# A change to a kernel

A Trainium2 kernel in raw Bass. Each change is traced through the code before it is run; then its result is given, and at the end why.

## The inputs

From the reference program:

~~~python
kernel_name = 'mk_lm_tower_d2_tok_ids256_r4_f3cadc'
~~~

The reference program's inputs, by name, type and shape:

~~~text
x: int32 [32, 512]
L0_tok_emb_table: float32 [25001, 64]
L0_tok_geo_table: float32 [25001, 64]
L0_tok_visit_table: float32 [25001, 24]
L0_tok_w_item: float32 [64, 64]
L0_tok_b_item: float32 [64]
L0_tok_w_geo: float32 [64, 64]
L0_tok_b_geo: float32 [64]
L0_tok_w_visit: float32 [24, 64]
L0_tok_b_visit: float32 [64]
L0_tok_w_fuse: float32 [192, 64]
L0_tok_b_fuse: float32 [64]
L0_tok_ln_gamma: float32 [64]
L0_tok_ln_beta: float32 [64]
L0_attn_ln1_g: float32 [64]
L0_attn_ln1_b: float32 [64]
L0_attn_mln_g: float32 [64]
L0_attn_mln_b: float32 [64]
L0_attn_w_in: float32 [64, 256]
L0_attn_conv_w: float32 [4, 128]
L0_attn_conv_b: float32 [128]
L0_attn_w_xproj: float32 [128, 100]
L0_attn_w_dt: float32 [4, 128]
L0_attn_b_dt: float32 [128]
L0_attn_A_log: float32 [128, 48]
L0_attn_D: float32 [128]
L0_attn_w_out: float32 [128, 64]
L0_attn_ln2_g: float32 [64]
L0_attn_ln2_b: float32 [64]
L0_attn_fc1_w: float32 [64, 128]
L0_attn_bn1_s: float32 [128]
L0_attn_bn1_b: float32 [128]
L0_attn_Wr: float32 [128, 128]
L0_attn_Wi: float32 [128, 128]
L0_attn_rb: float32 [128]
L0_attn_ib: float32 [128]
L0_attn_fc2_w: float32 [128, 64]
L0_attn_bn2_s: float32 [64]
L0_attn_bn2_b: float32 [64]
L0_ffn_sW1: float32 [64, 64]
L0_ffn_sb1: float32 [64]
L0_ffn_sW2: float32 [64, 128]
L0_ffn_sb2: float32 [128]
L0_ffn_sW3: float32 [128, 64]
L0_ffn_sb3: float32 [64]
L0_ffn_eW1: float32 [4, 64, 128]
L0_ffn_eb1: float32 [4, 128]
L0_ffn_eW2: float32 [4, 128, 64]
L0_ffn_eb2: float32 [4, 64]
L0_ffn_eW3: float32 [4, 64, 64]
L0_ffn_eb3: float32 [4, 64]
L0_ffn_gW: float32 [64, 4]
L0_ffn_gb: float32 [4]
L1_attn_edge_index: int32 [2, 16384]
L1_attn_edge_attr: float32 [16384, 3]
L1_attn_Wq: float32 [64, 64]
L1_attn_bq: float32 [64]
L1_attn_Wk: float32 [64, 64]
L1_attn_bk: float32 [64]
L1_attn_Wv: float32 [64, 64]
L1_attn_bv: float32 [64]
L1_attn_Wo: float32 [64, 64]
L1_attn_bo: float32 [64]
L1_attn_We: float32 [3, 8]
L1_attn_be: float32 [8]
L1_ffn_router_w: float32 [8, 64]
L1_ffn_w1: float32 [8, 64, 64]
L1_ffn_b1: float32 [8, 64]
L1_ffn_w2: float32 [8, 64, 64]
L1_ffn_b2: float32 [8, 64]
~~~

## The kernel

This version passes the check below. Parts that the changes do not touch are left out, as marked.

~~~python
from contextlib import ExitStack
import concourse.bass as bass
from concourse import mybir
F32 = mybir.dt.float32
BF16 = mybir.dt.bfloat16
I32 = mybir.dt.int32
ALU = mybir.AluOpType
ACT = mybir.ActivationFunctionType
AX = mybir.AxisListType
P = 128
SEQS, L, D = 32, 512, 64
C = L // P
G = SEQS * C
# ... lines 14 to 16 left out
DIN, DST, DTR = 128, 48, 4
CONV = 4
FD = 128
HEADS, HD = 8, 8
# ... lines 21 to 23 left out
ds = bass.ds
class Count:
    def __init__(self, base=0):
        self.base, self.n = base, 0
    def up(self):
        self.n += 1
        return 1
    @property
    def value(self):
        return self.base + self.n
def past(n):
    return n + 1
# ... lines 36 to 41 left out
def renew(nc):
    with nc.Block() as block:
        @block.sync
        def _(sp):
            numbers = sorted(nc.released_uncleared_semaphores)
            sp.sem_clear(range(numbers[0], numbers[-1] + 1))
def rows3(tile, g0, n):
    return tile[:, ds(g0, n), :]
def layer_norm(nc, name, src, dst, eps, gamma=None, beta=None):
    W = 16
    steps = G // W
    with ExitStack() as ctx:
# ... lines 54 to 61 left out
        spread = ctx.enter_context(nc.semaphore(f"{name}_spread"))
# ... lines 63 to 107 left out
def load(nc, name, pairs, gpsimd_pairs=()):
    with ExitStack() as ctx:
        landed = ctx.enter_context(nc.semaphore(f"{name}_landed"))
        block = ctx.enter_context(nc.Block())
        @block.sync
        def _(sp):
            for dst, src in pairs[::2]:
                sp.dma_start(dst, src).then_inc(landed, 16)
            sp.wait_ge(landed, 16 * len(pairs))
        @block.scalar
        def _(act):
            for dst, src in pairs[1::2]:
                act.dma_start(dst, src).then_inc(landed, 16)
# ... lines 121 to 126 left out
class Slots:
    def __init__(self, unroll, first, start, stop, last, count=SEQS):
        self.unroll, self.first, self.start, self.last, self.count = unroll, first, start, last, count
        self.turns = (stop - start) // unroll
    def run(self, eng, slot):
        for k in range(self.first, self.start):
            slot(0, k)
        with eng.Fori(0, self.turns) as i:
            for k in range(self.start, self.start + self.unroll):
                slot(i, k)
        for k in range(self.start + self.turns * self.unroll, self.last):
            slot(0, k)
    def live(self, i, k):
        return not isinstance(i, int) or 0 <= k < self.count
    def before(self, i, k):
        return max(0, min(k, self.count)) if isinstance(i, int) else i * self.unroll + k
    def through(self, i, k):
        return self.before(i, k + 1)
    def round_of(self, i, k):
        return i + k // self.unroll
def wait(eng, sem, n):
    if not isinstance(n, int) or n > 0:
        eng.wait_ge(sem, past(n))
def embed(nc, w, H):
    with ExitStack() as ctx:
# ... lines 152 to 165 left out
        at = [sb(f"at{p}", [P, C], I32) for p in range(2)]
# ... lines 167 to 192 left out
        with ExitStack() as run:
            sems = []
            def sem(name):
                sems.append(run.enter_context(nc.semaphore(name)))
                return sems[-1]
# ... lines 198 to 206 left out
            projected, gelus, fused, stored = sem("projected"), sem("gelus"), sem("fused"), sem("stored")
            landed = [sem(f"edge_landed{p}") for p in range(2)]
            fix_step, matched, shrunk = sem("edge_fix_step"), sem("edge_matched"), sem("edge_shrunk")
            arm(nc, sems)
# ... lines 211 to 214 left out
            def _(pool):
                def slot(i, k):
                    if live(i, k + 1):
# ... lines 218 to 220 left out
                        nc.gpsimd.tensor_copy(at[p][:], rows_at[:, ds(before(i, k + 1) * C, C)]).then_inc(at_ready, 1)
# ... lines 222 to 231 left out
            def _(pe):
                def slot(i, k):
                    p, q = k % 2, (k + 1) % 2
                    if live(i, k):
# ... lines 236 to 240 left out
                        nc.tensor.matmul(ps_vh[:], w_visit[:], visitT[p][:], start=True, stop=True).then_inc(projected, 1)
                    if live(i, k + 1):
                        pe.wait_ge(gathered[q], pipe.round_of(i, k + 1) * (16 * C) + 16 * C)
                        pe.sem_inc(passed, 1)
                        for c in range(C):
                            nc.tensor.transpose(ps_pair[:, c * P:(c + 1) * P], rows[q][:, c, 0:P], w["ident"][:])
                        for c in range(C):
                            last = nc.tensor.transpose(ps_visit[:, c * P:(c + 1) * P], rows[q][:, c, P:ROW],
                                                       w["ident"][:])
# ... lines 250 to 262 left out
            def _(vec):
                def search(i, k):
                    n, p = before(i, k), k % 2
                    wait(vec, landed[p], (pipe.round_of(i, k) + 1) * 16)
# ... lines 267 to 269 left out
                    vec.tensor_tensor(fixed[:], target[p][:], wrapped[:], ALU.add).then_inc(fix_step, 1)
# ... lines 271 to 276 left out
                    vec.tensor_reduce(w["last_of"][:, ds(n * C, C)], match[:], AX.X, ALU.max).then_inc(shrunk, 1)
                def slot(i, k):
                    if live(i, k + 1):
                        q = (k + 1) % 2
                        wait(vec, turned, through(i, k + 1))
                        wait(vec, projected, before(i, k))
# ... lines 283 to 290 left out
            def _(act):
                def slot(i, k):
                    p, q = k % 2, (k + 1) % 2
                    if live(i, k):
                        wait(act, projected, through(i, k))
                        wait(act, fused, before(i, k - 1))
                        nc.scalar.activation(pair_h[p][:], ps_ph[:], ACT.Gelu, bias=b_pair[:])
                        nc.scalar.activation(visit_h[p][0:D, :], ps_vh[:], ACT.Gelu, bias=b_visit[:]).then_inc(gelus, 1)
                    if live(i, k + 1):
                        wait(act, turned, through(i, k + 1))
                        nc.scalar.activation(visitT[q][:], ps_visit[:], ACT.Copy).then_inc(visit_copied, 1)
                    if live(i, k - 1):
                        wait(act, fused, through(i, k - 1))
                        act.sem_inc(passed, 1)
                        nc.scalar.activation(rows3(H, before(i, k - 1) * C, C), ps_fuse[:], ACT.Gelu).then_inc(stored, 1)
                pipe.run(act, slot)
            @block.sync
            def _(sp):
                def slot(i, k):
                    if live(i, k + 1):
# ... lines 311 to 313 left out
                        edges = ds(before(i, k + 1) * EDGE_STEP, EDGE_STEP)
# ... lines 315 to 317 left out
        layer_norm(nc, "tok_ln", H, H, 1e-5, gamma, beta)
        with ExitStack() as run:
# ... lines 320 to 322 left out
            def _(vec):
                W = 16
                with vec.Fori(0, G // W) as k:
                    vec.tensor_tensor(rows3(H, k * W, W), rows3(H, k * W, W),
                                      keep[:, ds(k * W, W)].unsqueeze(2).to_broadcast([P, W, D]),
                                      ALU.mult).then_inc(masked, 1)
                    vec.wait_ge(masked, k * 2 + 1)
                    vec.tensor_tensor(rows3(H, k * W, W), rows3(H, k * W, W), rows3(emb, k * W, W),
                                      ALU.add).then_inc(masked, 1)
def move(nc, name, dst, src):
    with ExitStack() as ctx:
        moved = ctx.enter_context(nc.semaphore(f"{name}_moved"))
        block = ctx.enter_context(nc.Block())
        @block.sync
        def _(sp):
            sp.dma_start(dst, src).then_inc(moved, 16)
            sp.wait_ge(moved, 16)
# ... lines 340 to 346 left out
def mamba_inputs(nc, w, H, X, scr):
    with ExitStack() as ctx:
# ... lines 349 to 352 left out
        w_in = sb("pre_w_in", [D, 2 * DIN])
        w_bc = sb("pre_w_bc", [DIN, 2 * DST])
        w_dtin = sb("pre_w_dtin", [DIN, DTR])
        w_dt = sb("pre_w_dt", [DTR, DIN])
        taps = sb("pre_taps", [DIN, CONV])
        conv_b = sb("pre_conv_b", [DIN, 1])
        dt_b = sb("pre_dt_b", [DIN, 1])
        load(nc, "pre_w", [
            (norms[0][:], spread_row(w["L0_attn_ln1_g"])), (norms[1][:], spread_row(w["L0_attn_ln1_b"])),
            (norms[2][:], spread_row(w["L0_attn_mln_g"])), (norms[3][:], spread_row(w["L0_attn_mln_b"])),
            (w_in[:], w["L0_attn_w_in"]), (w_bc[:], w["L0_attn_w_xproj"][:, DTR:]),
            (w_dtin[:], w["L0_attn_w_xproj"][:, 0:DTR]), (w_dt[:], w["L0_attn_w_dt"]),
            (taps[:], w["conv_taps"]), (conv_b[:], column(w["L0_attn_conv_b"])),
            (dt_b[:], column(w["L0_attn_b_dt"]))])
        layer_norm(nc, "ln_x", H, X, 1e-5)
        layer_norm(nc, "ln_1", X, T, 1e-3, norms[0], norms[1])
        layer_norm(nc, "ln_2", T, T, 1e-3, norms[2], norms[3])
        s = Stage(nc, ctx, "pre")
        cur = s.two("cur", [P, C, D])
        mT = s.one("mT", [D, L])
        conv = s.one("conv", [DIN, L])
        u, gate, delta = s.two("u", [DIN, L]), s.two("gate", [DIN, L]), s.two("delta", [DIN, L])
        parts = s.two("parts", [2 * DST, 3, L], BF16)
# ... lines 376 to 382 stand in the diff
        gated, u_ready, xdbl, dt_copied = (s.counter(n) for n in ("gated", "u_ready", "xdbl", "dt_copied"))
# ... lines 384 to 396 stand in the diff
                if live(i, k + 1):
                    wait(pool, turned, before(i, k))
                    nc.gpsimd.tensor_copy(cur[(k + 1) % 2][:], rows3(T, before(i, k + 1) * C, C)).then_inc(cur_ready, 1)
            pipe.run(pool, slot)
        @block.tensor
# ... lines 402 to 432 stand in the diff
            def convolve(i, k):
                wait(vec, projected, through(i, k))
                wait(vec, u_ready, before(i, k))
                step = Count(before(i, k) * (CONV - 1))
                xm = ps_xm[k % 2]
                vec.tensor_scalar(conv[:], xm[:], taps[:, CONV - 1:CONV], None, ALU.mult).then_inc(tap_done, step.up())
                for tap in range(CONV - 2, -1, -1):
                    lag = CONV - 1 - tap
                    wait(vec, tap_done, step.value)
                    done = vec.scalar_tensor_tensor(conv[:, lag:], xm[:, 0:L - lag], taps[:, tap:tap + 1],
                                                    conv[:, lag:], ALU.mult, ALU.add)
                    if tap:
                        done.then_inc(tap_done, step.up())
# ... lines 446 to 451 stand in the diff
                    nc.vector.tensor_copy(mT[:], ps_m[:]).then_inc(m_copied, 1)
                if live(i, k):
# ... lines 454 to 527 stand in the diff
AHEAD = 8
LOG_EPS = -27.631021115928547
def selective_scan(nc, w, X, scr):
    with ExitStack() as ctx:
        s = Stage(nc, ctx, "scan")
        GROUP = 3
        RING = 2 * GROUP
        A = s.one("A", [DIN, DST])
        skip, w_out = s.one("skip", [DIN, 1]), s.one("w_out", [DIN, D])
        sel_f = s.one("sel_f", [3 * NR, NR, P])
        sel = s.one("sel", [3 * NR, NR, P], BF16)
        ones, bias = s.one("ones", [P, L]), s.one("bias", [P, 1])
        load(nc, "scan_w", [(A[:], w["L0_attn_A_log"]), (skip[:], column(w["L0_attn_D"])),
                            (w_out[:], w["L0_attn_w_out"]), (sel_f[:], w["scan_select"])])
        pair_shape = [DIN, 2, L]
        delta, u, gate = s.two("delta", pair_shape), s.two("u", pair_shape), s.one("gate", pair_shape)
        bc = s.two("bc", [3 * NR, 2 * ROUNDS, 2, L], BF16)
        du, after = s.two("du", pair_shape), s.two("after", pair_shape)
# ... lines 546 to 550 left out
        ps_b = s.banks("ps_b", pair_shape)
        ps_c, ps_y = s.bank("ps_c", pair_shape), s.bank("ps_y", pair_shape)
        ps_o = ps_c[:, 0, :].rearrange("p (g d) -> p g d", d=D)
        passed, a_step, loaded, gate_in = (s.counter(n) for n in ("passed", "a_step", "loaded", "gate_in"))
# ... lines 555 to 557 left out
        y_taken, y_gated, projected, added = (s.counter(n) for n in ("y_taken", "y_gated", "projected", "added"))
        block = s.block()
        pipe = Slots(2, -1, 1, PAIRS - 1, PAIRS + 1, PAIRS)
        live, before, through = pipe.live, pipe.before, pipe.through
# ... lines 562 to 569 left out
        def _(sp):
            def slot(i, k):
                if live(i, k + 1):
# ... lines 573 to 576 left out
                    sp.dma_start(delta[p][:], scr["delta"][:, ds(pair * 2, 2), :]).then_inc(loaded, 16)
                    sp.dma_start(u[p][:], scr["u"][:, ds(pair * 2, 2), :]).then_inc(loaded, 16)
                    for part in range(3):
                        for half in range(2):
                            src = scr["bc"][half * DST:(half + 1) * DST, part, ds(pair * 2, 2), :]
                            sp.dma_start(bc[p][part * NR:(part + 1) * NR, half * ROUNDS:(half + 1) * ROUNDS],
                                         src.rearrange("(j r) s t -> r j (s t)", r=NR)
                                         .rearrange("r j (s t) -> r j s t", s=2)).then_inc(loaded, 16)
                if live(i, k):
                    wait(sp, y_gated, before(i, k))
                    sp.sem_inc(passed, 1)
                    sp.dma_start(gate[:], scr["gate"][:, ds(before(i, k) * 2, 2), :]).then_inc(gate_in, 16)
            pipe.run(sp, slot)
        @block.tensor
        def _(pe):
            def spread(dst, p, r, j, half):
                for s in range(2):
                    last = nc.tensor.matmul(dst[:, s, :], sel[:, r, :], bc[p][:, ds(half * ROUNDS + j, 1), s, :],
                                            start=True, stop=True)
                return last
            def output(i, k):
# ... lines 598 to 601 left out
                last.then_inc(projected, 1)
            def slot(i, k):
# ... lines 604 to 612 left out
                def y_item(r, j, first=False, final=False):
                    pe.wait_ge(weighted, done(item(i, k, j, r)))
                    for s in range(2):
                        last = nc.tensor.matmul(ps_y[:, s, :], w["ident"][:], ch[r % 2][:, s, :],
# ... lines 617 to 659 left out
        def _(act):
            def slot(i, k):
                if live(i, k):
                    act.wait_ge(loaded, past(through(i, k) * (16 * LOADS)))
                    act.wait_ge(prepared, past(through(i, k) * 3))
                    with act.Fori(0, ROUNDS) as j:
                        for r0 in range(0, NR, GROUP):
                            for r in range(r0, r0 + GROUP):
# ... lines 668 to 670 left out
                                nc.scalar.activation(decay[r % RING][:, :, 1:], delta[k % 2][:, :, 1:], ACT.Exp,
                                                     scale=A[:, ds(j * NR + r, 1)]).then_inc(decayed, 1)
                            for r in range(r0, r0 + GROUP):
# ... lines 674 to 676 left out
                                nc.scalar.activation(guard[r % RING][:], after[k % 2][:], ACT.Sigmoid,
                                                     scale=A[:, ds(j * NR + r, 1)], bias=bias[:]).then_inc(guarded, 1)
            act.sem_inc(decayed, AHEAD)
            act.sem_inc(guarded, AHEAD)
            nc.scalar.activation(A[:], A[:], ACT.Exp).then_inc(a_step, 1)
# ... lines 682 to 684 left out
        def _(pool):
# ... lines 686 to 691 left out
            def gate_output(i, k):
                wait(pool, y_taken, through(i, k))
                wait(pool, gate_in, through(i, k) * 16)
                nc.gpsimd.tensor_tensor(y[:], y[:], gate[:], ALU.mult).then_inc(y_gated, 1)
# ... lines 696 to 709 left out
        def _(vec):
            def prepare(i, k):
# ... lines 712 to 715 left out
                for s in range(2):
                    vec.tensor_tensor_scan(after[p][:, s, L - 2::-1], ones[:, 0:L - 1], delta[p][:, s, L - 1:0:-1],
                                           0.0, ALU.mult, ALU.add).then_inc(prepared, 1)
                vec.tensor_tensor(du[p][:], delta[p][:], u[p][:], ALU.mult).then_inc(prepared, 1)
            def take_y(i, k):
                vec.wait_ge(summed, done(through(i, k) * DST - 1))
                wait(vec, projected, before(i, k))
                vec.scalar_tensor_tensor(y[:], u[k % 2][:], skip[:], ps_y[:], ALU.mult, ALU.add).then_inc(y_taken, 1)
            def add_output(i, k):
                wait(vec, projected, through(i, k))
                pair = before(i, k)
                vec.tensor_tensor(rows3(X, pair * (2 * C), 2 * C), rows3(X, pair * (2 * C), 2 * C), ps_o,
                                  ALU.add).then_inc(added, 1)
            def slot(i, k):
# ... lines 730 to 732 left out
                def scan(r, j):
# ... lines 734 to 737 left out
                    vec.tensor_tensor_scan(h[r % 2][:].rearrange("p s t -> p (s t)"),
                                           decay[r % RING][:].rearrange("p s t -> p (s t)"),
                                           ps_b[r % 2][:].rearrange("p s t -> p (s t)"),
                                           0.0, ALU.mult, ALU.add).then_inc(scanned, 1)
# ... lines 742 to 802 left out
class Stage:
    def __init__(self, nc, ctx, name):
        self.nc, self.ctx, self.name, self.sems = nc, ctx, name, []
# ... lines 806 to 809 left out
    def bank(self, name, shape, dt=F32):
        return self.ctx.enter_context(self.nc.psum_tensor(f"{self.name}_{name}", shape, dt))
    def banks(self, name, shape, dt=F32):
        return [self.bank(f"{name}{p}", shape, dt) for p in range(2)]
    def counter(self, name):
        self.sems.append(self.ctx.enter_context(self.nc.semaphore(f"{self.name}_{name}")))
        return self.sems[-1]
    def counters(self, name):
        return [self.counter(f"{name}{p}") for p in range(2)]
# ... lines 819 to 821 left out
def fourier_mixer(nc, w, H):
    with ExitStack() as ctx:
# ... lines 824 to 857 left out
        cur = s.two("cur", [P, C, D])
        ps_a, ps_b = s.banks("ps_a", [P, L]), s.banks("ps_b", [P, L])
        ps_c, ps_d = s.banks("ps_c", [P, C, FD]), s.banks("ps_d", [P, L])
        passed, ready = s.counter("passed"), s.counter("ready")
# ... lines 862 to 882 left out
                        last = nc.tensor.transpose(ps_a[p][0:D, c * P:(c + 1) * P], cur[p][:, c, :], w["ident"][:])
# ... lines 884 to 961 left out
def router(nc, w, name, T, xT, route_w, experts):
    with ExitStack() as ctx:
        s = Stage(nc, ctx, f"{name}_route")
        logits = route_w["logits"]
        cur = s.two("cur", [P, C, D])
# ... lines 967 to 969 left out
        passed, ready = s.counter("passed"), s.counter("ready")
        cur_ready, turned = s.counters("cur_ready"), s.counters("turned")
        kept, copied = s.counters("kept"), s.counters("copied")
        scored, saved = s.counters("scored"), s.counters("saved")
# ... lines 974 to 989 left out
                        last = nc.tensor.transpose(ps_t[p][:, c * P:(c + 1) * P], cur[p][:, c, :], w["ident"][:])
# ... lines 991 to 1092 left out
GATE_ROWS = 2 * PART_ROW + E1
def gate_parts(nc, name, comb, parts, experts, ones):
    with ExitStack() as ctx:
        rest = ctx.enter_context(nc.sbuf_tensor(f"{name}_rest", [P, G, experts], F32))
        step = ctx.enter_context(nc.semaphore(f"{name}_step"))
# ... lines 1098 to 1113 left out
def expert_ffn(nc, w, H):
    with ExitStack() as outer:
# ... lines 1116 to 1127 left out
        with ExitStack() as ctx:
# ... lines 1129 to 1153 left out
            cur = s.two("cur", [P, C, GATE_ROWS])
# ... lines 1155 to 1170 left out
            passed, ready = s.counter("passed"), s.counter("ready")
# ... lines 1172 to 1174 left out
            spread, gated = s.counter("spread"), s.counter("gated")
# ... lines 1176 to 1190 left out
            def _(pe):
                def layer_1(i, k, n):
                    items = (n,) if n == E0 else (n, n + 1)
# ... lines 1194 to 1197 left out
                    for n in items:
                        up = slice(D, P) if n % 2 else slice(0, D)
# ... lines 1200 to 1225 left out
                        last = nc.tensor.transpose(ps_t[:, c * P:(c + 1) * P], cur[k % 2][:, c, :], w["ident"][:])
# ... lines 1227 to 1277 left out
            def _(act):
                def act_1(i, k, n):
                    wait(act, first, before(i, k) * N1 + n + 1)
                    if n == E0:
                        to, bias = s1[k % 2][:], sb1[:]
                    else:
                        to, bias = h1[n % 2][n // 2][:], eb1[:, n:n + 1]
                    m = D if n == E0 else P
                    nc.scalar.activation(to, ps_1[(k * N1 + n) % 2][0:m, :], ACT.Relu, bias=bias).then_inc(first_act, 1)
                def act_2(i, k, n):
# ... lines 1288 to 1290 left out
                    to, bias = (h2[n][k % 2], eb2[:, n:n + 1]) if n < 2 else (s2[k % 2], sb2[:])
# ... lines 1292 to 1309 left out
            def _(vec):
                def gate(i, k, q):
# ... lines 1312 to 1329 left out
def edge_bias(nc, w, bias_scr):
    with ExitStack() as ctx:
# ... lines 1332 to 1334 left out
        last, found = s.one("last", [P, C]), s.one("found", [P, C])
        at = s.one("at", [P, C], I32)
        attr = s.one("attr", [P, C, 3])
        we, be = s.one("we", [P, 3, HEADS]), s.one("be", [P, HEADS])
        value, term = s.one("value", [P, HEADS, C]), s.one("term", [P, HEADS, C])
        parts, rest = s.one("parts", [HEADS * C, 3, P], BF16), s.one("rest", [HEADS * C, P])
# ... lines 1341 to 1346 left out
        turned, high, rest_ready, mid = s.counter("turned"), s.counter("high"), s.counter("rest_ready"), s.counter("mid")
# ... lines 1348 to 1393 left out
            nc.tensor.transpose(ps_v[:], value[:].rearrange("p h c -> p (h c)"), w["ident"][:]).then_inc(turned, 1)
# ... lines 1395 to 1400 left out
PARTS = 3
# ... lines 1402 to 1406 left out
def edge_attention(nc, w, H):
# ... lines 1408 to 1417 left out
    with ExitStack() as ctx:
# ... lines 1419 to 1447 left out
        cur = s.one("cur", [P, C, D])
        parts, rest = s.one("parts", [P, PARTS, L], BF16), s.one("rest", [P, L])
# ... lines 1450 to 1459 left out
        ps_m = s.bank("ps_m", [P, L])
        passed, ready = s.counter("passed"), s.counter("ready")
# ... lines 1462 to 1478 left out
        pipe = Slots(UNROLL, -1, 4, SEQS - 2, SEQS + 4)
        live, before, through, round_of = pipe.live, pipe.before, pipe.through, pipe.round_of
# ... lines 1481 to 1553 left out
                    last = nc.tensor.transpose(ps_m[:, c * P:(c + 1) * P], o_rows[quad][:, c * P:(c + 1) * P], w["ident"][:])
# ... lines 1555 to 1572 left out
                            last = nc.tensor.transpose(ps_m[0:D, c * P:(c + 1) * P], cur[:, c, :], w["ident"][:])
# ... lines 1574 to 1583 left out
                        nc.tensor.transpose(ps_m[0:ROWS, 0:P], peaks[(k - 1) % UNROLL][:], w["ident"][:]).then_inc(pk_done, 1)
# ... lines 1585 to 1618 left out
        def _(act):
# ... lines 1620 to 1623 left out
            def slot(i, k):
                for step in range(STEPS):
# ... lines 1626 to 1637 left out
                    if live(i, k - 2):
# ... lines 1639 to 1643 left out
                        nc.scalar.activation(probs[quad][:, h, c:c + 2, :], ps_col[n % 2][:], ACT.Exp).then_inc(powered, 1)
                    if step == 5 and live(i, k + 1):
                        wait(act, qk_rest, through(i, k + 1))
                        nc.scalar.activation(parts[:, 1, :], rest[:], ACT.Copy).then_inc(qk_mid, 1)
                    if step == 7 and live(i, k - 1):
                        wait(act, pk_rest, through(i, k - 1))
                        nc.scalar.activation(peak_parts[:, 1, :], peak_rest[:], ACT.Copy).then_inc(pk_mid, 1)
            pipe.run(act, slot)
        @block.vector
        def _(vec):
            def normalise(i, k, quad):
# ... lines 1655 to 1661 left out
                vec.tensor_tensor(o_norm[:, :, quad, :].rearrange("p c (h x) -> p c h x", x=HD), o[:, :, :, 0:HD],
                                  share[:].unsqueeze(3).to_broadcast([P, C, QUAD, HD]), ALU.mult).then_inc(normed, 1)
            def slot(i, k):
                for step in range(STEPS):
# ... lines 1666 to 1672 left out
                    if step == 0 and live(i, k - 4):
                        wait(vec, out_done, through(i, k - 4))
                        g0 = before(i, k - 4) * C
                        vec.tensor_tensor(rows3(H, g0, C), rows3(H, g0, C),
                                          ps_m[:, 0:C * D].rearrange("p (c d) -> p c d", d=D), ALU.add).then_inc(added, 1)
                    if step == 2 and live(i, k + 1):
                        wait(vec, turned, through(i, k + 1))
                        wait(vec, v_done, before(i, k + 1))
                        nc.vector.tensor_copy(xT[0:D, :], ps_m[0:D, :]).then_inc(x_copied, 1)
                    if step == 4 and live(i, k + 1):
                        wait(vec, qk_high, through(i, k + 1))
                        wait(vec, qk_low, before(i, k + 1))
                        vec.tensor_tensor(rest[:], ps_m[:], parts[:, 0, :], ALU.subtract).then_inc(qk_rest, 1)
                    if step == 6 and live(i, k + 1):
                        wait(vec, qk_mid, through(i, k + 1))
                        vec.tensor_tensor(parts[:, 2, :], rest[:], parts[:, 1, :], ALU.subtract).then_inc(qk_low, 1)
# ... lines 1689 to 1707 left out
                    if step == 14 and live(i, k - 3):
                        wait(vec, n_turned, through(i, k - 3))
                        wait(vec, out_done, before(i, k - 3))
                        nc.vector.tensor_copy(oT[0:D, :], ps_m[0:D, :]).then_inc(n_copied, 1)
            vec.tensor_scalar(wqk[:, 0:D], wqk[:, 0:D], HD ** -0.5, None, ALU.mult).then_inc(ready, 1)
            pipe.run(vec, slot)
def gelu_experts(nc, w, H):
    pairs = E1 // 2
    with ExitStack() as outer:
# ... lines 1717 to 1730 left out
        with ExitStack() as ctx:
# ... lines 1732 to 1746 left out
            cur = s.two("cur", [P, C, GATE_ROWS])
            gT = s.two("gT", [GATE_ROWS, L])
            gb = s.two("gb", [GATE_ROWS, L], BF16)
            gb_ready, ready = s.counter("gb_ready"), s.counter("ready")
            h = [s.two(f"h{q}", [P, L]) for q in range(pairs)]
            hg = [s.two(f"hg{q}", [P, L]) for q in range(pairs)]
            ps_t = s.bank("ps_t", [GATE_ROWS, L])
            ps_1, ps_g = s.banks("ps_1", [P, L]), s.banks("ps_g", [P, L])
            ps_e = s.bank("ps_e", [P, L])
            ps_o = s.bank("ps_o", [P, C, D])
# ... lines 1757 to 1763 left out
            spread, gated = s.counter("spread"), s.counter("gated")
            out_done, added = s.counter("out_done"), s.counter("added")
            block = s.block()
            pipe = Slots(2, -1, 2, SEQS - 1, SEQS + 1)
            live, before, through = pipe.live, pipe.before, pipe.through
            @block.gpsimd
            def _(pool):
                def slot(i, k):
                    if live(i, k + 1):
                        wait(pool, first, before(i, k) * pairs)
                        nc.gpsimd.tensor_copy(x[(k + 1) % 2][:], xT[:, ds(before(i, k + 1) * L, L)]).then_inc(x_ready, 1)
                        wait(pool, turned, before(i, k))
                        nc.gpsimd.tensor_copy(cur[(k + 1) % 2][:], gates[:, ds(before(i, k + 1) * C, C), :]).then_inc(cur_ready, 1)
                pipe.run(pool, slot)
            @block.tensor
            def _(pe):
                def first_layers(i, k, q):
# ... lines 1781 to 1784 left out
                    for u in range(2):
                        up = slice(u * D, (u + 1) * D)
                        nc.tensor.matmul(ps_1[u][:], w1[up, q // 2, :], x[k % 2][up, :],
                                         start=True, stop=True).then_inc(first, 1)
                def spread_gates(i, k, q):
                    wait(pe, gated, before(i, k) * pairs + q - 1)
# ... lines 1791 to 1794 left out
                def turn_gates(i, k, tiles):
# ... lines 1796 to 1799 left out
                    for c in tiles:
                        last = nc.tensor.transpose(ps_t[:, c * P:(c + 1) * P], cur[k % 2][:, c, :], w["ident"][:])
                    if C - 1 in tiles:
                        last.then_inc(turned, 1)
                def output_halves(i, k):
                    wait(pe, gated, through(i, k) * pairs)
# ... lines 1806 to 1843 left out
                pe.wait_ge(ready, past(1))
                pipe.run(pe, slot)
            @block.scalar
            def _(act):
                def slot(i, k):
                    for q in range(pairs):
                        if live(i, k):
                            wait(act, first, before(i, k) * pairs + q + 1)
                            if q == 0:
                                wait(act, gated, before(i, k - 1) * pairs)
                            nc.scalar.activation(h[q][k % 2][:], ps_1[q % 2][:], ACT.Gelu, bias=b1[:, q:q + 1]).then_inc(gelus, 1)
                        if q == 1 and live(i, k - 1):
                            wait(act, halved, through(i, k - 1))
                            wait(act, out_done, before(i, k - 1))
                            nc.scalar.activation(halves[:], ps_e[:], ACT.Copy).then_inc(halves_ready, 1)
                    if live(i, k + 1):
                        wait(act, gT_ready, through(i, k + 1))
                        wait(act, spread, before(i, k) * pairs)
                        nc.scalar.activation(gb[(k + 1) % 2][:], gT[(k + 1) % 2][:], ACT.Copy).then_inc(gb_ready, 1)
                pipe.run(act, slot)
            @block.vector
            def _(vec):
                def slot(i, k):
                    if live(i, k):
                        for q in range(pairs):
                            wait(vec, spread, before(i, k) * pairs + q + 1)
                            wait(vec, gelus, before(i, k) * pairs + q + 1)
                            if q == 0:
                                wait(vec, halved, before(i, k - 1))
                            vec.tensor_tensor(hg[q][k % 2][:], h[q][k % 2][:], ps_g[q % 2][:], ALU.mult).then_inc(gated, 1)
                    if live(i, k + 1):
                        wait(vec, turned, through(i, k + 1))
                        wait(vec, halved, before(i, k))
                        nc.vector.tensor_copy(gT[(k + 1) % 2][:], ps_t[:]).then_inc(gT_ready, 1)
                    if live(i, k - 1):
                        wait(vec, out_done, through(i, k - 1))
                        g0 = before(i, k - 1) * C
# ... lines 1881 to 1887 stand in the diff
        ident = ctx.enter_context(nc.sbuf_tensor("ident", [P, P], F32))
# ... lines 1889 to 1910 stand in the diff
            @block.sync
            def _(sp):
                sp.dma_start(out.rearrange("b (c p) d -> p (b c) d", p=P), H[:]).then_inc(written, 16)
                sp.wait_ge(written, 16)
def layouts(inputs):
    import numpy as np
    a = {}
    for name, x in inputs.items():
        a[name] = np.ascontiguousarray(np.asarray(x))
    ids = a.pop("x")
    a["ids"] = np.ascontiguousarray(ids.reshape(G, P).T)
    a["table"] = np.concatenate([a.pop("L0_tok_emb_table"), a.pop("L0_tok_geo_table"), a.pop("L0_tok_visit_table")], axis=1)
    a["conv_taps"] = np.ascontiguousarray(a.pop("L0_attn_conv_w").T)
    a["scan_select"] = np.tile(np.repeat(np.eye(NR, dtype=np.float32)[:, :, None], P, axis=2), (3, 1, 1))
    a["eb1_columns"] = np.ascontiguousarray(a.pop("L0_ffn_eb1").T)
    a["eb2_columns"] = np.ascontiguousarray(a.pop("L0_ffn_eb2").reshape(E0 // 2, P).T)
    a["router_columns"] = np.ascontiguousarray(a.pop("L1_ffn_router_w").T)
# ... lines 1928 to 1933 left out
    a["edge_bases"] = (EDGE_STEP * np.arange(SEQS, dtype=np.float32)).reshape(1, SEQS)
# ... lines 1935 to 1952 left out
def kernel(**inputs):
# ... lines 1954 to 1957 left out
    w = {n: nc.dram_tensor(f"in_{n}", a.shape, mybir.dt.from_np(a.dtype), kind="ExternalInput").ap() for n, a in arrays.items()}
    out = nc.dram_tensor("out", (SEQS, L, D), F32, kind="ExternalOutput").ap()
    program(nc, w, out)
    r = _run(nc, [{f"in_{n}": a for n, a in arrays.items()}], core_ids=[0])
    return r.results[0]["out"]
~~~

## The check

Each version is built for the chip and then run in the instruction-level simulator with its race detector on. The run must end, and the outputs must be finite and agree with the reference within bounds. A version can fail by a data race, a semaphore race, a deadlock, NaN or inf, wrong values, a read of memory that it has not written, or a refusal by the build. The simulator fills memory that was never written with NaN and refuses most reads of bytes that still belong to an earlier tile. The race detector takes semaphore waits and drains, with what follows from them, as order. Queue order serves between TensorE's matmuls and transposes, except in the row-tile case below; on another engine it does not order a compute instruction's write after an earlier compute instruction's read, whatever the distance. It also counts as data races, when nothing orders them, two engines on one PSUM bank and 32-partition quadrant, reads included; two matmuls from different row tiles of one tiling mode into one bank and quadrant; and two Pool instructions in which different Q7 cores both read or both write the same 16 partitions, the cores being counted from each operand's start partition. A wait on an engine's compute instruction covers its earlier compute instructions. Most reads of SBUF or PSUM bytes last written under another tensor's name are refused, padding included.

## Change 1, to the kernel above

~~~diff
--- before.py
+++ after.py
@@ -376,7 +376,7 @@
         rest, dts = s.one("rest", [2 * DST, L]), s.one("dts", [DTR, L])
         size, soft = s.one("size", [DIN, L]), s.one("soft", [DIN, L])
         ps_m = s.bank("ps_m", [D, L])
-        ps_xm, ps_res = s.banks("ps_xm", [DIN, L]), s.bank("ps_res", [DIN, L])
+        ps_xm, ps_res = s.banks("ps_xm", [DIN, L]), s.banks("ps_res", [DIN, L])
         ps_bc, ps_dt, ps_delta = s.bank("ps_bc", [2 * DST, L]), s.bank("ps_dt", [DTR, L]), s.bank("ps_delta", [DIN, L])
         passed, cur_ready, turned, m_copied = (s.counter(n) for n in ("passed", "cur_ready", "turned", "m_copied"))
         projected, tap_done, convolved = s.counter("projected"), s.counter("tap_done"), s.counter("convolved")
@@ -384,13 +384,13 @@
         dt_spread, soft_step, softened = s.counter("dt_spread"), s.counter("soft_step"), s.counter("softened")
         soft_max, delta_ready = s.counter("soft_max"), s.counter("delta_ready")
         high, rest_ready, mid, split = (s.counter(n) for n in ("high", "rest_ready", "mid", "split"))
-        saved = s.counters("saved")
+        in_dram = {"gate_u": s.counters("gate_u_saved"), "bc": s.counters("bc_saved"), "delta": s.counters("delta_saved")}
         block = s.block()
-        SAVES = 4
-        pipe = Slots(2, -1, 2, SEQS - 1, SEQS + 1)
+        TRANSFERS = {"gate_u": 2, "bc": 1, "delta": 1}
+        pipe = Slots(2, -1, 3, SEQS - 1, SEQS + 2)
         live, before, through = pipe.live, pipe.before, pipe.through
-        def is_saved(eng, i, k):
-            wait(eng, saved[k % 2], pipe.round_of(i, k) * (16 * SAVES))
+        def is_saved(eng, what, i, k):
+            wait(eng, in_dram[what][k % 2], pipe.round_of(i, k) * (16 * TRANSFERS[what]))
         @block.gpsimd
         def _(pool):
             def slot(i, k):
@@ -402,31 +402,33 @@
         def _(pe):
             def slot(i, k):
                 if live(i, k + 1):
+                    q = (k + 1) % 2
                     wait(pe, cur_ready, through(i, k + 1))
                     wait(pe, m_copied, before(i, k + 1))
                     pe.sem_inc(passed, 1)
                     for c in range(C):
-                        last = nc.tensor.transpose(ps_m[:, c * P:(c + 1) * P], cur[(k + 1) % 2][:, c, :], w["ident"][:])
+                        last = nc.tensor.transpose(ps_m[:, c * P:(c + 1) * P], cur[q][:, c, :], w["ident"][:])
                     last.then_inc(turned, 1)
                 if live(i, k - 1):
-                    wait(pe, dt_copied, through(i, k - 1))
-                    wait(pe, delta_ready, before(i, k - 1))
+                    wait(pe, u_ready, through(i, k - 1))
+                    wait(pe, dt_copied, before(i, k - 1))
+                    wait(pe, rest_ready, before(i, k - 1))
                     pe.sem_inc(passed, 1)
-                    nc.tensor.matmul(ps_delta[:], w_dt[:], dts[:], start=True, stop=True).then_inc(dt_spread, 1)
+                    nc.tensor.matmul(ps_dt[:], w_dtin[:], u[(k - 1) % 2][:], start=True, stop=True)
+                    nc.tensor.matmul(ps_bc[:], w_bc[:], u[(k - 1) % 2][:], start=True, stop=True).then_inc(xdbl, 1)
                 if live(i, k + 1):
                     wait(pe, m_copied, through(i, k + 1))
                     wait(pe, convolved, before(i, k))
-                    wait(pe, gated, before(i, k + 1))
+                    wait(pe, gated, before(i, k))
                     pe.sem_inc(passed, 1)
-                    nc.tensor.matmul(ps_xm[(k + 1) % 2][:], w_in[:, 0:DIN], mT[:], start=True, stop=True)
-                    nc.tensor.matmul(ps_res[:], w_in[:, DIN:], mT[:], start=True, stop=True).then_inc(projected, 1)
-                if live(i, k):
-                    wait(pe, u_ready, through(i, k))
-                    wait(pe, dt_copied, before(i, k))
-                    wait(pe, rest_ready, before(i, k))
+                    nc.tensor.matmul(ps_xm[q][:], w_in[:, 0:DIN], mT[:], start=True, stop=True)
+                    nc.tensor.matmul(ps_res[q][:], w_in[:, DIN:], mT[:], start=True, stop=True).then_inc(projected, 1)
+                if live(i, k - 1):
+                    wait(pe, dt_copied, through(i, k - 1))
+                    wait(pe, soft_step, before(i, k - 1) * 2)
+                    wait(pe, soft_max, before(i, k - 1))
                     pe.sem_inc(passed, 1)
-                    nc.tensor.matmul(ps_dt[:], w_dtin[:], u[k % 2][:], start=True, stop=True)
-                    nc.tensor.matmul(ps_bc[:], w_bc[:], u[k % 2][:], start=True, stop=True).then_inc(xdbl, 1)
+                    nc.tensor.matmul(ps_delta[:], w_dt[:], dts[:], start=True, stop=True).then_inc(dt_spread, 1)
             pipe.run(pe, slot)
         @block.vector
         def _(vec):
@@ -446,6 +448,11 @@
                     else:
                         done.then_inc(convolved, 1)
             def slot(i, k):
+                if live(i, k - 2):
+                    wait(vec, dt_spread, through(i, k - 2))
+                    wait(vec, delta_ready, before(i, k - 2))
+                    wait(vec, soft_step, before(i, k - 2) * 2 + 1)
+                    vec.tensor_scalar(size[:], ps_delta[:], dt_b[:], 0.0, ALU.add, ALU.max).then_inc(soft_max, 1)
                 if live(i, k + 1):
                     wait(vec, turned, through(i, k + 1))
                     wait(vec, projected, before(i, k + 1))
@@ -454,74 +461,68 @@
                     convolve(i, k)
                 if live(i, k - 1):
                     p = (k - 1) % 2
+                    wait(vec, xdbl, through(i, k - 1))
+                    wait(vec, dt_spread, before(i, k - 1))
+                    nc.vector.tensor_copy(dts[:], ps_dt[:]).then_inc(dt_copied, 1)
+                if live(i, k - 2):
+                    wait(vec, softened, through(i, k - 2))
+                    wait(vec, soft_max, through(i, k - 2))
+                    is_saved(vec, "delta", i, k - 2)
+                    vec.tensor_tensor(delta[k % 2][:], size[:], soft[:], ALU.add).then_inc(delta_ready, 1)
+                if live(i, k - 1):
                     wait(vec, high, through(i, k - 1))
                     wait(vec, split, before(i, k - 1))
                     vec.tensor_tensor(rest[:], ps_bc[:], parts[p][:, 0, :], ALU.subtract).then_inc(rest_ready, 1)
-                    wait(vec, softened, before(i, k - 1))
-                    wait(vec, dt_spread, through(i, k - 1))
-                    wait(vec, delta_ready, before(i, k - 1))
-                    wait(vec, soft_step, before(i, k - 1) * 2 + 1)
-                    vec.tensor_scalar(size[:], ps_delta[:], dt_b[:], 0.0, ALU.add, ALU.max).then_inc(soft_max, 1)
                     wait(vec, mid, through(i, k - 1))
                     vec.tensor_tensor(parts[p][:, 2, :], rest[:], parts[p][:, 1, :], ALU.subtract).then_inc(split, 1)
-                if live(i, k):
-                    wait(vec, xdbl, through(i, k))
-                    wait(vec, dt_spread, before(i, k))
-                    nc.vector.tensor_copy(dts[:], ps_dt[:]).then_inc(dt_copied, 1)
-                if live(i, k - 1):
-                    wait(vec, softened, through(i, k - 1))
-                    wait(vec, soft_max, through(i, k - 1))
-                    is_saved(vec, i, k - 1)
-                    vec.tensor_tensor(delta[p][:], size[:], soft[:], ALU.add).then_inc(delta_ready, 1)
             pipe.run(vec, slot)
         @block.scalar
         def _(act):
             def slot(i, k):
-                if live(i, k - 1):
-                    q = (k - 1) % 2
-                    wait(act, xdbl, through(i, k - 1))
-                    is_saved(act, i, k - 1)
-                    nc.scalar.activation(parts[q][:, 0, :], ps_bc[:], ACT.Copy).then_inc(high, 1)
-                if live(i, k):
-                    wait(act, projected, through(i, k))
-                    is_saved(act, i, k)
-                    nc.scalar.activation(gate[k % 2][:], ps_res[:], ACT.Silu).then_inc(gated, 1)
-                    wait(act, convolved, through(i, k))
-                    wait(act, xdbl, before(i, k - 1))
-                    nc.scalar.activation(u[k % 2][:], conv[:], ACT.Silu, bias=conv_b[:]).then_inc(u_ready, 1)
-                if live(i, k - 1):
-                    wait(act, rest_ready, through(i, k - 1))
-                    nc.scalar.activation(parts[q][:, 1, :], rest[:], ACT.Copy).then_inc(mid, 1)
-                    wait(act, dt_spread, through(i, k - 1))
-                    wait(act, delta_ready, before(i, k - 1))
-                    step = Count(before(i, k - 1) * 2)
+                if live(i, k - 2):
+                    wait(act, dt_spread, through(i, k - 2))
+                    wait(act, delta_ready, before(i, k - 2))
+                    step = Count(before(i, k - 2) * 2)
                     nc.scalar.activation(soft[:], ps_delta[:], ACT.Abs, bias=dt_b[:]).then_inc(soft_step, step.up())
                     wait(act, soft_step, step.value)
                     nc.scalar.activation(soft[:], soft[:], ACT.Exp, scale=-1.0).then_inc(soft_step, step.up())
                     wait(act, soft_step, step.value)
                     nc.scalar.activation(soft[:], soft[:], ACT.Ln, bias=1.0).then_inc(softened, 1)
+                if live(i, k):
+                    wait(act, projected, through(i, k))
+                    is_saved(act, "gate_u", i, k)
+                    nc.scalar.activation(gate[k % 2][:], ps_res[k % 2][:], ACT.Silu).then_inc(gated, 1)
+                    wait(act, convolved, through(i, k))
+                    wait(act, xdbl, before(i, k - 1))
+                    nc.scalar.activation(u[k % 2][:], conv[:], ACT.Silu, bias=conv_b[:]).then_inc(u_ready, 1)
+                if live(i, k - 1):
+                    q = (k - 1) % 2
+                    wait(act, xdbl, through(i, k - 1))
+                    is_saved(act, "bc", i, k - 1)
+                    nc.scalar.activation(parts[q][:, 0, :], ps_bc[:], ACT.Copy).then_inc(high, 1)
+                    wait(act, rest_ready, through(i, k - 1))
+                    nc.scalar.activation(parts[q][:, 1, :], rest[:], ACT.Copy).then_inc(mid, 1)
             pipe.run(act, slot)
         @block.sync
         def _(sp):
+            def save(what, name, i, k, ready, tile):
+                wait(sp, ready, through(i, k))
+                sp.sem_inc(passed, 1)
+                at = ds(before(i, k), 1)
+                dst = scr[name][:, :, at, :] if name == "bc" else scr[name][:, at, :]
+                sp.dma_start(dst, tile.unsqueeze(2 if name == "bc" else 1)).then_inc(in_dram[what][k % 2], 16)
             def slot(i, k):
+                if live(i, k - 2):
+                    save("delta", "delta", i, k - 2, delta_ready, delta[k % 2][:])
                 if live(i, k):
-                    wait(sp, gated, through(i, k))
-                    sp.sem_inc(passed, 1)
-                    sp.dma_start(scr["gate"][:, ds(before(i, k), 1), :], gate[k % 2][:].unsqueeze(1)).then_inc(saved[k % 2], 16)
-                    wait(sp, u_ready, through(i, k))
-                    sp.sem_inc(passed, 1)
-                    sp.dma_start(scr["u"][:, ds(before(i, k), 1), :], u[k % 2][:].unsqueeze(1)).then_inc(saved[k % 2], 16)
+                    save("gate_u", "gate", i, k, gated, gate[k % 2][:])
+                    save("gate_u", "u", i, k, u_ready, u[k % 2][:])
                 if live(i, k - 1):
-                    p = (k - 1) % 2
-                    wait(sp, split, through(i, k - 1))
-                    sp.sem_inc(passed, 1)
-                    sp.dma_start(scr["bc"][:, :, ds(before(i, k - 1), 1), :], parts[p][:].unsqueeze(2)).then_inc(saved[p], 16)
-                    wait(sp, delta_ready, through(i, k - 1))
-                    sp.sem_inc(passed, 1)
-                    sp.dma_start(scr["delta"][:, ds(before(i, k - 1), 1), :], delta[p][:].unsqueeze(1)).then_inc(saved[p], 16)
+                    save("bc", "bc", i, k - 1, split, parts[(k - 1) % 2][:])
             pipe.run(sp, slot)
-            for p in range(2):
-                sp.wait_ge(saved[p], past(16 * SAVES * (SEQS // 2)))
+            for what, sems in in_dram.items():
+                for p in range(2):
+                    sp.wait_ge(sems[p], past(16 * TRANSFERS[what] * (SEQS // 2)))
 NR = 12
 ROUNDS = DST // NR
 PAIRS = SEQS // 2
@@ -1881,7 +1882,7 @@
                         vec.tensor_tensor(rows3(H, g0, C), rows3(H, g0, C), ps_o[:], ALU.add).then_inc(added, 1)
                 nc.vector.tensor_copy(pick_b[:], pick[:]).then_inc(ready, 1)
                 pipe.run(vec, slot)
-def program(nc, w, out):
+def program(nc, w, out, upto=99, since=0):
     with ExitStack() as ctx:
         w["gathered"] = [ctx.enter_context(nc.semaphore(f"gathered{n}")) for n in range(3)]
         w["last_of"] = ctx.enter_context(nc.sbuf_tensor("last_of", [P, SEQS * C], F32))
@@ -1889,22 +1890,30 @@
         load(nc, "consts", [(ident[:], w["identity"])])
         w["ident"] = ident
         H = ctx.enter_context(nc.sbuf_tensor("H", [P, G, D], F32))
-        embed(nc, w, H)
+        if since:
+            load(nc, 'since', [(H[:], w['H_in'])])
+        else:
+            embed(nc, w, H)
         scr = {n: nc.dram_tensor(f"scratch_{n}", shape, dt).ap() for n, shape, dt in (
             ("H", (P, G, D), F32), ("gate", (DIN, SEQS, L), F32), ("u", (DIN, SEQS, L), F32),
             ("delta", (DIN, SEQS, L), F32), ("bc", (2 * DST, 3, SEQS, L), BF16))}
-        move(nc, "spill", scr["H"], H[:])
-        mamba_inputs(nc, w, H, H, scr)
-        selective_scan(nc, w, H, scr)
+        if upto >= 1 and since < 1:
+            move(nc, "spill", scr["H"], H[:])
+            mamba_inputs(nc, w, H, H, scr)
+            selective_scan(nc, w, H, scr)
         w["scr_H"] = scr["H"]
-        renew(nc)
-        fourier_mixer(nc, w, H)
-        renew(nc)
-        expert_ffn(nc, w, H)
-        renew(nc)
-        edge_attention(nc, w, H)
-        renew(nc)
-        gelu_experts(nc, w, H)
+        if upto >= 2 and since < 2:
+            renew(nc)
+            fourier_mixer(nc, w, H)
+        if upto >= 3 and since < 3:
+            renew(nc)
+            expert_ffn(nc, w, H)
+        if upto >= 4 and since < 4:
+            renew(nc)
+            edge_attention(nc, w, H)
+        if upto >= 5:
+            renew(nc)
+            gelu_experts(nc, w, H)
         with ExitStack() as run:
             written = run.enter_context(nc.semaphore("written"))
             block = run.enter_context(nc.Block())
~~~

### Trace

1. The diff, hunk by hunk.
   - `ps_res` goes from one bank to two (`s.banks`).
   - `saved` becomes `in_dram`, three pairs of counters with `TRANSFERS` of 2, 1 and 1. `Slots(2, -1, 2, SEQS - 1, SEQS + 1)` becomes `Slots(2, -1, 3, SEQS - 1, SEQS + 2)`. `is_saved` takes a name.
   - PE: `ps_dt`/`ps_bc` move to item k-1 and come second. `ps_res[q]` is used. The `ps_delta` matmul is now last, with new waits.
   - VectorE: `size` and `delta` move to item k-2, and `dts` to k-1.
   - ScalarE: the soft chain moves to k-2 and comes first; `parts` stays at k-1 and comes last.
   - SP: a `save` helper and new final waits.
   - `program`: `upto=99, since=0` guards.

2. PSUM space. `ps_m` 1, `ps_xm` 2, `ps_res` 2, `ps_bc` 1, `ps_dt` 1, `ps_delta` 1: 8 banks, each 512 fp32 = 2048 bytes. The Trainium skill gives 8 banks of 2 KiB per partition, so the total is exactly full. The `layer_norm` calls come before `Stage(nc, ctx, "pre")` and hold their tensors in their own `ExitStack`, so nothing printed adds a ninth. Closed on the printed lines.

3. Semaphores. Seven names through `convolved`, four through `dt_copied`, three through `softened`, two through `delta_ready`, four through `split`: 20, plus 6 instead of 2, so 26. The core has 256; the number held by unprinted stages cannot be formed, but growth is 4. They come from `s.counter`, so they join `s.sems` like the others, and the `past(n)` offset treats them the same way.

4. Trip counts. `turns = (31 - 3)//2 = 14`. Prologue k = -1..2; loop k = 3, 4 with i = 0..13 covers items 3..30; epilogue from 3+28 = 31 gives 31, 32, 33. Inside the loop `live` is always true: the smallest k-2 is 1 and the largest k+1 is 31, both in range. Slot 33 gives k-2 = 31, so the last delta is produced. Parity holds because i adds 2. `round_of(i, 3) = i + 1` for item 2i+3 is right; `round_of(i, 1) = i` for item 2i+1 is right.

5. PE waits, with slot 5 as the middle trip.
   - Item 4's X step waits `u_ready` 5, `dt_copied` 4, `rest_ready` 4. Is the old `ps_bc` fully read? VectorE's subtract into `rest` waits `high`, so `rest_ready` 4 covers both readers of item 3. `ps_dt` is covered by `dt_copied` 4.
   - Projection of item 6 writes `ps_xm[0]` and `ps_res[0]`, last used by item 4. `wait(pe, convolved, before(i, k))` = 5 and `wait(pe, gated, before(i, k))` = 5 cover items 0..4. The looser `gated` wait suits two banks.
   - `ps_delta` for item 4 waits `dt_copied` 5, `soft_step` 8 and `soft_max` 4. Item 3's Abs is increment 7 and its `size` read is `soft_max` 4. Both readers are done.

6. Two engines on one bank. ScalarE's Abs and VectorE's `size` both read `ps_delta`. VectorE waits `soft_step, before(i, k - 2) * 2 + 1`; for item 3 that is 7, exactly the Abs. PE cannot write item 4 until 8 and `soft_max` 4. For `ps_bc`, `high` separates the ScalarE read from the VectorE read, and `xdbl` separates both from PE. `ps_res[p]` has only PE and ScalarE, joined by `projected` and `gated`. `ps_dt` has PE and VectorE only, and `xdbl` follows both of its matmuls. No overlap.

7. SBUF reuse.
   - `dts`: VectorE waits `dt_spread, before(i, k - 1)`, so the earlier matmul has read it.
   - `size`: `delta_ready, before(i, k - 2)` covers the read by VectorE's own earlier add; queue order is not relied on.
   - `soft`: ScalarE waits the same `delta_ready` count, and each chain step waits `soft_step`.
   - `rest`: `split` k-1 covers VectorE's own read; the `mid` wait for the previous item came before that split.
   - `u[k % 2]`: `xdbl, before(i, k - 1)` counts items 0..k-2, and u[k % 2] last held item k-2, now read by PE in slot k-1. Both its save and the gate save are covered by `gate_u`.
   - `conv`: `u_ready, before(i, k)` is unchanged. `mT` and `cur` waits are unchanged as well.
   - `delta[k % 2]` equals parity (k-2), matching the save's `delta[k % 2]`, and the writer waits `is_saved(vec, "delta", i, k - 2)`.
   - `parts[q]`: ScalarE waits `bc` saved before its high part. VectorE's third part follows `mid`, which follows that wait.

8. DMA counters: can other increments meet a wait early? For `gate_u`, item 6 has round 3 and waits 96. By then only items 0, 2, 4 of that parity have issued two transfers each, because item 6's gate save needs `gated`, which comes after the wait. So 96 is reachable only in full. `bc` and `delta` have one transfer per round and the same argument. This matters because the Trainium skill warns that transfers sharing a semaphore can fill a count early; here none later is in flight. Final waits are 512, 256 and 256, matching 16 items per parity, so scratch is complete before the scan loads it.

9. Deadlock, ordering slot k. First trips: slot -1 only transposes, copies and projects item 0; slot 0 convolves and activates item 0; slot 1 runs X(0), then dt, then D(0); slot 2 starts the soft chain. For general k:
   - PE's transpose and X(k-1) need only slot k-1 results.
   - ScalarE's soft chain (k-2) needs D(k-2) and the add (k-3), both from slot k-1. VectorE's `size` then needs that Abs.
   - VectorE's `mT` copy needs PE's transpose; PE's projection then needs the copy.
   - VectorE's convolution needs the projection of k, from slot k-1. Its `dts` copy needs X(k-1). PE's D(k-1) then needs `dts` and the slot k `size` and Exp, all earlier.
   - VectorE's add needs `softened` (k-2), first on ScalarE. Its `rest` needs `high`, which ScalarE reaches after `convolved` of k, already issued.
   - `mid` then needs `rest_ready`, and `split` needs `mid`: an alternation, not a cycle.
   - SP saves delta(k-2), gate, u, bc(k-1); the buffers waited on were issued to the queue two slots earlier.
   No cycle.

10. Tail. Slot 32: X(31) waits `u_ready` 32; D(31) waits `soft_step` 62 and `soft_max` 31, both produced in slot 32 for item 30. Slot 33: the soft chain and `size` of item 31, then the add waits `delta` round 15, i.e. 240, then the save. All counts are produced.

11. Shapes and names. The bc save is [96, 3, 1, 512] both sides; the others are [128, 1, 512]. `p` on VectorE and `q` on PE are set under the same `live` condition that later uses them. `program(nc, w, out)` takes the defaults, so every stage runs and `w['H_in']` is never touched. The `renew` calls keep their places.

12. Weighing. Riskiest is the single `ps_delta` bank, written at k-1 and read one slot later by two engines. It closes on `wait(pe, soft_step, before(i, k - 1) * 2)` with the `soft_max` wait beside it. The exactly full PSUM is the remaining small risk. The arithmetic per item is unchanged, so values should match; a pass is forecast.

Verdict before the run: it passes the check (chance of passing: 91 in 100).

### Result

The version passed the check.

## Why change 1 passed

A near version deadlocked:

~~~text
DeadlockException: Deadlock detected!
simulate(): machine quiescent with 6 timeline(s) still parked — deadlock:
  Core 0: ACT waits for SP, SP waits for ACT.
  The program has branches, so an instruction said to be still to come may never run.
  Core 0: ACT is stuck at I-1942 (Activation, kernel.py:494): pre_saved0 (Sem169) is 49 and must be >= 65. SP I-2087 (DMACopy, kernel.py:512) would add 16, but comes 1 instruction after I-2086, where SP is stuck; 8 more instructions would add to it.
[cut]
~~~

From that version to this one (the hunks that bear on the fault; 2 others are left out):

~~~diff
--- before.py
+++ after.py
@@ -385,11 +385,11 @@
         soft_max, delta_ready = s.counter("soft_max"), s.counter("delta_ready")
         high, rest_ready, mid, split = (s.counter(n) for n in ("high", "rest_ready", "mid", "split"))
-        saved = s.counters("saved")
+        in_dram = {"gate_u": s.counters("gate_u_saved"), "bc": s.counters("bc_saved"), "delta": s.counters("delta_saved")}
         block = s.block()
-        SAVES = 4
+        TRANSFERS = {"gate_u": 2, "bc": 1, "delta": 1}
         pipe = Slots(2, -1, 3, SEQS - 1, SEQS + 2)
         live, before, through = pipe.live, pipe.before, pipe.through
-        def is_saved(eng, i, k):
-            wait(eng, saved[k % 2], pipe.round_of(i, k) * (16 * SAVES))
+        def is_saved(eng, what, i, k):
+            wait(eng, in_dram[what][k % 2], pipe.round_of(i, k) * (16 * TRANSFERS[what]))
         @block.gpsimd
         def _(pool):
@@ -491,5 +491,5 @@
                 if live(i, k):
                     wait(act, projected, through(i, k))
-                    is_saved(act, i, k)
+                    is_saved(act, "gate_u", i, k)
                     nc.scalar.activation(gate[k % 2][:], ps_res[k % 2][:], ACT.Silu).then_inc(gated, 1)
                     wait(act, convolved, through(i, k))
@@ -506,24 +506,22 @@
         @block.sync
         def _(sp):
+            def save(what, name, i, k, ready, tile):
+                wait(sp, ready, through(i, k))
+                sp.sem_inc(passed, 1)
+                at = ds(before(i, k), 1)
+                dst = scr[name][:, :, at, :] if name == "bc" else scr[name][:, at, :]
+                sp.dma_start(dst, tile.unsqueeze(2 if name == "bc" else 1)).then_inc(in_dram[what][k % 2], 16)
             def slot(i, k):
+                if live(i, k - 2):
+                    save("delta", "delta", i, k - 2, delta_ready, delta[k % 2][:])
                 if live(i, k):
-                    wait(sp, gated, through(i, k))
-                    sp.sem_inc(passed, 1)
-                    sp.dma_start(scr["gate"][:, ds(before(i, k), 1), :], gate[k % 2][:].unsqueeze(1)).then_inc(saved[k % 2], 16)
-                    wait(sp, u_ready, through(i, k))
-                    sp.sem_inc(passed, 1)
-                    sp.dma_start(scr["u"][:, ds(before(i, k), 1), :], u[k % 2][:].unsqueeze(1)).then_inc(saved[k % 2], 16)
-                if live(i, k - 2):
-                    wait(sp, delta_ready, through(i, k - 2))
-                    sp.sem_inc(passed, 1)
-                    sp.dma_start(scr["delta"][:, ds(before(i, k - 2), 1), :], delta[k % 2][:].unsqueeze(1)).then_inc(saved[k % 2], 16)
+                    save("gate_u", "gate", i, k, gated, gate[k % 2][:])
+                    save("gate_u", "u", i, k, u_ready, u[k % 2][:])
                 if live(i, k - 1):
-                    p = (k - 1) % 2
-                    wait(sp, split, through(i, k - 1))
-                    sp.sem_inc(passed, 1)
-                    sp.dma_start(scr["bc"][:, :, ds(before(i, k - 1), 1), :], parts[p][:].unsqueeze(2)).then_inc(saved[p], 16)
+                    save("bc", "bc", i, k - 1, split, parts[(k - 1) % 2][:])
             pipe.run(sp, slot)
-            for p in range(2):
-                sp.wait_ge(saved[p], past(16 * SAVES * (SEQS // 2)))
+            for what, sems in in_dram.items():
+                for p in range(2):
+                    sp.wait_ge(sems[p], past(16 * TRANSFERS[what] * (SEQS // 2)))
 NR = 12
 ROUNDS = DST // NR
~~~

The likeliest break was ScalarE's save wait before it rewrites `gate`. The deciding rule comes from the code: a wait must not count a transfer that the queue issues behind work the waiter has yet to do.

The near version kept one pair `saved` for four transfers an item. For item 2 ScalarE waited for 4 × 16 = 64, which `past` makes 65. The message shows `pre_saved0` at 49: three transfers of item 0, by the program order likely gate, u and bc. The fourth, `delta` of item 0, was issued by SP in slot 2 only after `wait(sp, gated, through(i, k))` for item 2, and ScalarE raises `gated` only after its stuck wait. The message says ACT and SP wait for each other; that the parked SP instruction is this `gated` wait is likely.

Now `is_saved(act, "gate_u", i, k)` waits for 32 on a counter that only gate and u of the same parity raise. Item 0 supplies both in slot 0, so `delta` is not in the count. SP also issues `delta` for k-2 before the gate save. Each of the two edits without the other was not run.

On a chip. No chip run of this version is shown, and a pass in the simulator leaves that open.

The trace in hindsight. The forecast was right. Steps 8 and 9 decided it. Step 8 counted `gate_u` by itself: item 6 waits for 96, which is three items of two transfers of 16. Step 9 put SP's `delta` save ahead of gate and u and found the buffers waited on issued two slots earlier. One false step: step 9 says "PE's transpose and X(k-1) need only slot k-1 results", but the transpose waits `cur_ready` for item k+1, which Pool raises in slot k. Pool waits only `turned` for items through k-1, so no cycle follows. The pass settles step 2's full eight banks and step 3's unprinted semaphore total for this build.

To carry over. When one output of a pipeline stage is moved to a later slot, recount every completion counter that it shares with earlier outputs. Check that no wait needs a transfer which the issuing queue places behind work that depends on the waiter.
